# A change to a kernel

A Trainium2 kernel in raw Bass. Each change is traced through the code before it is run; then its result is given, and at the end why.

## The inputs

From the reference program:

~~~python
kernel_name = 'mk_adj_preln_d2_adj_r2_7977ea'
_drawn_inputs = setup_inputs
def setup_inputs(seed: int=0):
    np.random.seed(seed)
    _w = jnp.asarray
    def _rec_inputs():
        import jax
        import jax.numpy as jnp
        _gk = jax.random.key(seed)
        x = -0.0005207 + 1.001 * jax.random.normal(jax.random.fold_in(_gk, 1), (8192, 128), jnp.float32)
        _a = jax.random.bernoulli(jax.random.fold_in(_gk, 2), 0.000976562, (8192, 8192))
        adj = _a.astype(jnp.int32)
        return (x, adj)
    x, adj = _rec_inputs()
    def _L0_gnn_setup():
        import jax, jax.numpy as jnp
        import numpy as np
        N, D, H = (4096, 128, 128)
        KEEP_RATIO = 0.5
        TEMP = 1.0
        COS_EPS = 0.0001
        NEG = -9000000000000000.0
        def _cos_normalize(x):
            n = jnp.linalg.norm(x, axis=-1, keepdims=True)
            return x / jnp.maximum(n, COS_EPS)
        key = jax.random.key(seed)
        k1, k2, k3, k4 = jax.random.split(key, 4)
        features = jax.random.normal(k1, (N, D), dtype=jnp.float32)
        adj = jax.random.randint(k2, (N, N), 0, 2, dtype=jnp.int32)
        Wq = jax.random.normal(k3, (H, D), dtype=jnp.float32) * 0.001
        Wk = jax.random.normal(k4, (H, D), dtype=jnp.float32) * 0.001
        return {'features': features, 'adj': adj, 'Wq': Wq, 'Wk': Wk}
    _L0_gnn_all = _L0_gnn_setup()
    _L0_gnn_in = {k: v for k, v in _L0_gnn_all.items() if k in ('Wq', 'Wk')}
    del _L0_gnn_all
    def _L1_gnn_setup():
        import jax, jax.numpy as jnp
        import numpy as np
        N = 4096
        D_IN = 128
        D_OUT = 128
        NEG_INF = -9000000000000000.0
        key = jax.random.key(seed)
        k1, k2, k3, k4 = jax.random.split(key, 4)
        node_features = jax.random.normal(k1, (N, D_IN), dtype=jnp.float32)
        adjacency_matrix = jax.random.randint(k2, (N, N), 0, 2, dtype=jnp.int32)
        W = jax.random.normal(k3, (D_OUT, D_IN), dtype=jnp.float32) / np.sqrt(D_IN)
        b_W = jnp.zeros((D_OUT,), dtype=jnp.float32)
        a_vec = jax.random.normal(k4, (2 * D_OUT,), dtype=jnp.float32) / np.sqrt(2 * D_OUT)
        b_a = jnp.zeros((1,), dtype=jnp.float32)
        return {'node_features': node_features, 'adjacency_matrix': adjacency_matrix, 'W': W, 'b_W': b_W, 'a_vec': a_vec, 'b_a': b_a}
    _L1_gnn_all = _L1_gnn_setup()
    _L1_gnn_in = {k: v for k, v in _L1_gnn_all.items() if k in ('W', 'b_W', 'a_vec', 'b_a')}
    del _L1_gnn_all
    return {'x': x, 'adj': adj, 'L0_gnn_Wq': _L0_gnn_in['Wq'], 'L0_gnn_Wk': _L0_gnn_in['Wk'], 'L1_gnn_W': _L1_gnn_in['W'], 'L1_gnn_b_W': _L1_gnn_in['b_W'], 'L1_gnn_a_vec': _L1_gnn_in['a_vec'], 'L1_gnn_b_a': _L1_gnn_in['b_a']}
def setup_inputs(seed=0):
    import zlib
    import numpy as np
    out = dict(_drawn_inputs(seed))
    spreads = {'L1_gnn_b_W': (0.0, 0.1)}
    factors = {}
    for name, (base, spread) in spreads.items():
        noise = np.random.default_rng([zlib.crc32(name.encode()), seed]).standard_normal(out[name].shape)
        drawn = base * np.exp(spread * noise) if base else spread * noise
        out[name] = jnp.asarray(drawn.astype(out[name].dtype))
    for name, factor in factors.items():
        out[name] = (out[name] * factor).astype(out[name].dtype)
    return out
~~~

## The kernel

This version passes the check below. Parts that the changes do not touch are left out, as marked.

~~~python
import concourse.bass as bass
from concourse import mybir
from contextlib import ExitStack
class Chain:
    def __init__(self, eng, sem):
        self.eng, self.sem, self.at, self.n = eng, sem, 0, 0
    def __call__(self, instruction):
        self.n += 1
        instruction.then_inc(self.sem, 1)
        self.eng.wait_ge(self.sem, self.at + self.n)
    def add(self, instruction):
        self.n += 1
# ... lines 13 to 17 left out
        self.start, self.first, self.per = self.at + self.n, first, per
        self.at, self.n = self.start + (i - first) * per, 0
    def ended(self, end):
        assert self.n == self.per, (self.n, self.per)
        self.at, self.n = self.start + (end - self.first) * self.per, 0
def peel(eng, link, first, end, body):
    before = link.n if link else 0
    body(first, True)
    per = link.n - before if link else 0
    with eng.Fori(first + 1, end) as i:
# ... lines 28 to 30 left out
    if link:
        link.ended(end)
def adjacency_layers(nc, x, adj, wq, wk, w, b_w, a_vec, b_a, out):
    fp32, fp16, bf16, i32, fp8 = mybir.dt.float32, mybir.dt.float16, mybir.dt.bfloat16, mybir.dt.int32, mybir.dt.float8e4
    ALU, ACT, AX = mybir.AluOpType, mybir.ActivationFunctionType, mybir.AxisListType
    N, D = x.shape
    P = 128
# ... lines 38 to 49 left out
    S, K = 24, 5
    QT, C = 8, 27
    NQ = T // QT
    SPAN = ((0, 4), (2, 8), (5, 11), (8, 14), (12, 18), (15, 21), (18, 24), (21, 27))
    GIVEN = (range(0, 4), range(4, 8), range(8, 11), range(11, 14), range(14, 18), range(18, 21), range(21, 24), range(24, 27))
    SETS = ((range(0, 2), range(2, 4)), (range(4, 6), range(6, 8)), (range(8, 11),), (range(11, 14),),
            (range(14, 16), range(16, 18)), (range(18, 21),), (range(21, 24),), (range(24, 27),))
    MOST, WIDE = 4, 6 * P
    SLOTS = K + MOST
    PAIRED = [(end - first) for first, end in SPAN]
    AT1, MASKS1 = 8, 10
    GR1, CR1 = 7, 28
    RN, ONE = D, D + 1
    ROW = D + 2
    CODE, ID, OFF, REC = D, D + S, D + S + 1, D + S + 2
# ... lines 65 to 84 left out
    def block_rows_of(tab, t, n):
        b, s = divmod(t, TB)
        return tab[1 + b * TB * P:1 + (b + 1) * TB * P, :].rearrange("(p s) c -> p s c", s=TB)[:, s:s + n, :]
    ctx = ExitStack()
    with ctx:
        def sb(name, shape, dt=fp32):
            return ctx.enter_context(nc.sbuf_tensor(name, shape, dt))
        def sem(name):
            return ctx.enter_context(nc.semaphore(name))
        ident, below, iota = sb("ident", [P, P]), sb("below", [P, P]), sb("iota", [P, WIDE], fp16)
# ... lines 95 to 98 left out
        edge_at = sb("edge_at", [P, C])
# ... lines 100 to 109 left out
        idx_own, idx_shared = sb("idx_own", [P, T, K], i32), sb("idx_shared", [P, NQ, C], i32)
# ... lines 111 to 165 left out
        expo.append(keyi[:, :].rearrange("p (a s) -> p a s", a=2))
# ... lines 167 to 170 left out
        ps = [ctx.enter_context(nc.psum_tensor(f"ps{i}", [P, 512], fp32))[:, :] for i in range(8)]
        keys_ps = ps[0:2]
        pv_ps, E_ps, second_ps, off_ps = ps[2:4], ps[4:6], ps[6], ps[7]
        off0_ps = ps[2]
        def spread(a, n):
            return a.unsqueeze(2).to_broadcast([P, a.shape[1], n])
        def repeat(a, n):
            return a.unsqueeze(1).to_broadcast([P, n, a.shape[1]])
# ... lines 179 to 187 left out
        def loads_sync(sp):
# ... lines 189 to 192 left out
            for k, m in enumerate((wq, wk, w)):
# ... lines 194 to 206 left out
            for p, tab in enumerate((tab0, tab1)):
                sp.dma_start(tab[0:1, :], edge_row[:, p, :]).then_inc(s_edge, 16)
        def constants_gpsimd(pool):
            link = Chain(pool, s_cpool)
            link(nc.gpsimd.memset(ident[:, :], 0.0))
            nc.gpsimd.affine_select(out=ident[:, :], in_=ident[:, :], compare_op=ALU.not_equal,
# ... lines 213 to 224 left out
            nc.gpsimd.iota(edge_at[:, :], [[P, C]], base=K, channel_multiplier=1,
# ... lines 226 to 233 left out
        def weights_tensor(pe):
            pe.wait_ge(s_const, 2)
            pe.wait_ge(s_w, 128)
            nc.tensor.transpose(ps[3][:, 0:D], wraw[:, 0:D], ident[:, :])
            nc.tensor.transpose(ps[3][:, D:2 * D], wraw[:, D:2 * D], ident[:, :])
            nc.tensor.matmul(ps[3][:, 2 * D:3 * D], wraw[:, D:2 * D], wraw[:, 0:D], start=True, stop=True).then_inc(s_wt, 1)
            nc.tensor.transpose(ps[7][:, 0:D], wraw[:, 2 * D:3 * D], ident[:, :])
            nc.tensor.matmul(ps[7][:, D:D + 2], wraw[:, 2 * D:3 * D], avec[:, :], start=True, stop=True)
            nc.tensor.matmul(ps[7][:, 2 * D:3 * D], column[0:1, 0:1].to_broadcast([1, P]), brow[0:1, 0:D], start=True, stop=True)
            pe.wait_ge(s_asum, 1)
            nc.tensor.matmul(ps[7][:, 3 * D:3 * D + 1], bcol[:, 0:1].to_broadcast([P, P]), asum[:, :], start=True, stop=False)
            nc.tensor.matmul(ps[7][:, 3 * D:3 * D + 1], column[0:1, 0:1].to_broadcast([1, P]), brow[0:1, D:D + 1], start=False,
                             stop=True).then_inc(s_wt, 1)
        def constants_vector(dve, link):
# ... lines 248 to 255 left out
            for u in range(QT):
                nc.vector.memset(shift[:, u:u + 1], P * SPAN[u][0] + 0.5).then_inc(s_cdve, 1)
# ... lines 258 to 260 left out
            for b in range(BITS):
                nc.vector.tensor_scalar(fold[:, b, :], ident[:, :], float(1 << (POS + b + ONE8)), None,
                                        ALU.mult).then_inc(s_cdve, 1)
        MADE = 2 + HR + 2 + QT + BITS
        def weights_vector(dve):
# ... lines 266 to 268 left out
            nc.vector.tensor_scalar(proj[:, 0:2 * D], ps[3][:, 0:2 * D], 1.0 / KEEP, None, ALU.mult).then_inc(s_wcopied, 1)
            nc.vector.tensor_scalar(proj[:, 2 * D:3 * D], ps[3][:, 2 * D:3 * D], KEEP ** -2, None,
                                    ALU.mult).then_inc(s_wcopied, 1)
            dve.wait_ge(s_wt, 2)
            nc.vector.tensor_copy(wa[:, :], ps[7][:, 0:ROW]).then_inc(s_wcopied, 1)
            nc.vector.tensor_copy(bias[:, :], ps[7][:, 2 * D:3 * D]).then_inc(s_wcopied, 1)
            nc.vector.tensor_copy(c0[:, :], ps[7][:, 3 * D:3 * D + 1]).then_inc(s_wcopied, 1)
        COPIED = 5
        class Second:
# ... lines 278 to 292 left out
                act.wait_ge(self.var, i + 1)
                if i >= 1:
                    act.wait_ge(self.stats, i)
                nc.scalar.activation(lnv[:, :], mv2[i % 2][:, :, 1], ACT.Ln, bias=eps[:, :]).then_inc(self.root, 1)
                act.wait_ge(self.root, 2 * i + 1)
                nc.scalar.activation(root0[:, :], lnv[:, :], ACT.Exp, scale=-0.5).then_inc(self.root, 1)
            def vector_stats(self, dve, link, i):
                dve.wait_ge(self.root, 2 * i + 2)
                link(nc.vector.tensor_tensor(newton[:, :], root0[:, :], root0[:, :], ALU.mult))
                link(nc.vector.scalar_tensor_tensor(out=newton[:, :], in0=mv2[i % 2][:, :, 1], scalar=EPS, in1=newton[:, :],
                                                    op0=ALU.add, op1=ALU.mult))
                link(nc.vector.tensor_scalar(newton[:, :], newton[:, :], -0.5, 1.5, ALU.mult, ALU.add))
                two = slice(2 * i, 2 * i + 2)
                link(nc.vector.tensor_tensor(rstd_all[:, two], newton[:, :], root0[:, :], ALU.mult))
                nc.vector.scalar_tensor_tensor(out=nb_all[:, two], in0=mv2[i % 2][:, :, 0], scalar=-1.0, in1=rstd_all[:, two],
                                               op0=ALU.mult, op1=ALU.mult).then_inc(self.stats, 1)
            def scalar_h(self, act, i):
                act.wait_ge(self.stats, i + 1)
                if i >= 1:
                    act.wait_ge(self.tr, i)
                for p in range(2):
                    t = 2 * i + p
                    last = nc.scalar.activation(h2[:, p, :], res[:, t, :], ACT.Relu, bias=nb_all[:, t:t + 1],
                                                scale=rstd_all[:, t:t + 1])
                    last.then_inc(self.h, 1)
            def tensor_tr(self, pe, i):
                pe.wait_ge(self.h, 2 * i + 2)
                if i >= 1:
                    pe.wait_ge(self.rows, 2 * i)
                for p in range(2):
                    last = nc.tensor.transpose(second_ps[:, p * D:(p + 1) * D], h2[:, p, :], ident[:, :])
                last.then_inc(self.tr, 1)
            def scalar_hT(self, act, i):
                act.wait_ge(self.tr, i + 1)
                if i >= 1:
                    act.wait_ge(self.pr, i)
                nc.scalar.activation(hT2[:, :], second_ps[:, 0:2 * D], ACT.Copy,
                                     accum_out=hsum[:, i:i + 1]).then_inc(self.hT, 1)
            def tensor_pr(self, pe, i):
                pe.wait_ge(self.hT, i + 1)
                for p in range(2):
                    last = nc.tensor.matmul(second_ps[:, p * 256:p * 256 + ROW], hT2[:, p * D:(p + 1) * D], wa[:, :],
                                            start=True, stop=True)
                last.then_inc(self.pr, 1)
            def scalar_rows(self, act, i):
                act.wait_ge(self.pr, i + 1)
                if i >= 1:
                    act.wait_ge(self.stored, 16 * i)
                got_ps = second_ps.rearrange("p (s c) -> p s c", s=2)
                nc.scalar.activation(tw[:, :, 0:D + 1], got_ps[:, :, 0:D + 1], ACT.Copy).then_inc(self.rows, 1)
                nc.scalar.activation(s1_all[:, 2 * i:2 * i + 2], got_ps[:, :, D + 1], ACT.Identity,
                                     bias=c0[:, :]).then_inc(self.rows, 1)
                act.wait_ge(self.rows, 2 * i + 2)
                act.dma_start(self.rows_at(tab1, 2 * i, 2), tw[:, :, :]).then_inc(self.stored, 16)
            def all_stored(self, eng):
                eng.wait_ge(self.stored, 16 * PAIRS)
        s_var, s_dev, s_n2, s_nrm = sem("t0_variances"), sem("t0_deviations"), sem("t0_norms2"), sem("t0_norms")
        s_ln, s_h, s_tr, s_hT = sem("t0_stats"), sem("t0_h"), sem("t0_transposed"), sem("t0_hT")
        s_qk, s_k, s_sq, s_rows, s_kp = sem("t0_qk"), sem("t0_k"), sem("t0_squares"), sem("t0_rows"), sem("t0_keys")
        s_tst, s_kc, s_res0 = [sem(f"t0_stored_{p}") for p in range(HR)], sem("t0_keys_copied"), sem("t0_residuals")
        s_free, s_n, s_off = sem("keys_free"), sem("spill_counts"), sem("spill_offsets")
        s_took = sem("spill_offsets_taken")
        s_R, s_E, s_Eev, s_idx = sem("owner_mask"), sem("owner_rows"), sem("owner_rows_copied"), sem("shared_idx_written")
        s_own, s_last = sem("own_idx_written"), sem("last_own_gathered")
        s_g = [[sem(f"{tag}_gathered_{q}") for q in range(GR)] for tag in ("own", "spill")]
        s_prod, s_red, s_ex = sem("l0_products"), sem("l0_scores"), sem("l0_weights")
        s_dg, s_W, s_pv, s_fin = sem("l0_diag"), sem("l0_spill_weights"), sem("l0_weighted"), sem("l0_finished")
        s_ch0, s_flagT, s_flag, s_miss = sem("l0_chain"), sem("flag_transposed"), sem("flag_set"), sem("flag_columns")
        second = Second("second", block_rows_of)
        pos[0] = 0
        R1 = [take(WIDE) for _ in range(4)]
        mask = [take(WIDE // 2).bitcast(bf16) for _ in range(MASKS1)]
        sc = [take(K + WIDE) for _ in range(2)]
        WT = [take(WIDE).rearrange("p (s c) -> p s c", c=P) for _ in range(2)]
        outb = [take(D) for _ in range(4)]
        assert pos[0] <= RING * PIECE
        pos[0] = g_at
        GO = [take(K * ROW).rearrange("p (s c) -> p s c", s=K) for _ in range(GR1)]
        GS = take(CR1 * ROW).rearrange("p (s c) -> p s c", s=CR1)
        rest = [h2[:, p, :] for p in range(2)]
# ... lines 373 to 379 stand in the diff
        s_R1 = sem("l1_owner_mask")
        s_go = [*s_g[0], *s_g[1][0:GR1 - GR]]
        go_before = [16 * K * len(range(q, T, GR)) for q in range(GR)]
        go_before[(T - 1) % GR] -= 16 * (K - 3)
        go_before += [16 * sum(len(GIVEN[t % QT]) for t in range(q, T, GR)) for q in range(GR)]
        s_gs = [sem(f"l1_spill_gathered_{u}") for u in range(QT)]
        s_T, s_sc, s_ex1, s_tr1 = sem("l1_edge_scores"), sem("l1_scores"), sem("l1_exp"), sem("l1_weights_transposed")
        s_WT, s_dg1, s_pv1, s_rows1 = sem("l1_spill_weights"), sem("l1_diag"), sem("l1_weighted"), sem("l1_rows")
        s_out = [sem(f"l1_stored_{q}") for q in range(4)]
        def span(t):
            first, end = SPAN[t % QT]
            return first, end - first
        def runs(t):
            g, n = C * (t // QT) + GIVEN[t % QT][0], len(GIVEN[t % QT])
            a = min(n, CR - g % CR)
            return [(0, a, g % CR)] + ([(a, n, 0)] if a < n else [])
        def shared(t, c):
            v = t if c in GIVEN[t % QT] else t - 1
            return v, K + c - GIVEN[v % QT][0], (C * (t // QT) + c) % CR
        def paired(t):
            return sum(PAIRED) * (t // QT) + sum(PAIRED[0:t % QT])
        def sets(t):
            return sum(map(len, SETS)) * (t // QT) + sum(map(len, SETS[0:t % QT]))
        def made(t):
            return 2 * t + sum(len(runs(v)) for v in range(t))
        def red(t):
# ... lines 406 to 416 stand in the diff
        def lists_sync(sp):
            for t in range(T):
                sp.wait_ge(s_rows1, t + 1)
                sp.dma_start(out_b[t // TB, t % TB], outb[t % 4]).then_inc(s_out[t % 4], 16)
            for q in range(4):
                sp.wait_ge(s_out[q], 16 * (T // 4))
        def lists_gpsimd(pool):
            second.all_stored(pool)
            for t in range(T):
                (h, u), q = divmod(t, QT), t % GR1
                if t >= GR1:
                    pool.wait_ge(s_pv1, t - GR1 + 1)
                for c in GIVEN[u]:
                    pool.indirect_dma_start(
                        out=GS[:, (C * h + c) % CR1, :], out_offset=None, in_=tab1,
                        in_offset=bass.IndirectOffsetOnAxis(ap=idx_shared[:, h, c:c + 1], axis=0),
                        bounds_check=None).then_inc(s_gs[u], 16)
                for s in range(K):
                    pool.indirect_dma_start(
                        out=GO[q][:, s, :], out_offset=None, in_=tab1,
                        in_offset=bass.IndirectOffsetOnAxis(ap=idx_own[:, t, s:s + 1], axis=0),
                        bounds_check=None).then_inc(s_go[q], 16)
        def lists_tensor(pe):
            pe.wait_ge(s_hm, 1)
            nc.tensor.matmul(mean_ps[:, 0:D], hmean[:, 0:1].to_broadcast([P, P]), wa[:, 0:D], start=True,
                             stop=True).then_inc(s_mean, 1)
# ... lines 443 to 453 stand in the diff
                p, (first, n) = t % 2, span(t)
                pe.wait_ge(s_ex1, t + 1)
                if t >= 1:
                    pe.wait_ge(s_WT, 2 * t)
                for c in range(n):
                    last = nc.tensor.transpose(WT_ps[c // 4][:, c % 4 * P:(c % 4 + 1) * P],
                                               sc[p][:, K + c * P:K + (c + 1) * P], ident[:, :])
                last.then_inc(s_tr1, 1)
            def weighted(t):
                p, q, h, (first, n) = t % 2, t % GR1, t // QT, span(t)
                pe.wait_ge(s_dg1, t + 1)
                pe.wait_ge(s_WT, 2 * t + 2)
                if t >= 2:
                    pe.wait_ge(s_rows1, t - 1)
                for s in range(K + n):
                    lhs = diag[p][:, s, :] if s < K else WT[p][:, s - K, :]
                    rhs = GO[q][:, s, :] if s < K else GS[:, (C * h + first + s - K) % CR1, :]
                    last = nc.tensor.matmul(out_ps[p][:, 0:ROW], lhs, rhs, start=s == 0, stop=s == K + n - 1)
                last.then_inc(s_pv1, 1)
            edge_scores(0)
            edge_scores(1)
            for t in range(T):
                transposes(t)
                if t + 2 < T:
                    edge_scores(t + 2)
                weighted(t)
        def lists_scalar(act):
            def copy_weights(t):
                p, (first, n) = t % 2, span(t)
                act.wait_ge(s_tr1, t + 1)
                if t >= 2:
                    act.wait_ge(s_pv1, t - 1)
                for b in range(2):
                    m = min(n - 4 * b, 4)
                    if m > 0:
                        last = nc.scalar.copy(WT[p][:, 4 * b:4 * b + m, :],
                                              WT_ps[b][:, 0:m * P].rearrange("p (s c) -> p s c", s=m))
                        last.then_inc(s_WT, 1 if n > 4 else 2)
            def own_weights(t):
                p, (first, n) = t % 2, span(t)
                act.wait_ge(s_sc, t + 1)
                nc.scalar.activation(sc[p][:, 0:K + n * P], sc[p][:, 0:K + n * P], ACT.Exp,
                                     bias=negm[:, p:p + 1]).then_inc(s_ex1, 1)
                act.wait_ge(s_ex1, t + 1)
                if t >= 2:
                    act.wait_ge(s_pv1, t - 1)
                for s in range(K):
                    last = nc.scalar.activation(diag[p][:, s, :], ident[:, :], ACT.Copy, scale=sc[p][:, s:s + 1])
                last.then_inc(s_dg1, 1)
            for t in range(AT1):
                masks1_scalar(act, t)
            for t in range(T + 1):
                if t >= 1:
                    copy_weights(t - 1)
                if t < T:
                    own_weights(t)
                if t + AT1 < T:
                    masks1_scalar(act, t + AT1)
        def lists_vector(dve):
            link = Chain(dve, s_ch1)
            def finish(t):
                p = t % 2
                link(nc.vector.scalar_tensor_tensor(out=rest[p], in0=meanb[:, :], scalar=none_all[:, t:t + 1],
                                                    in1=res[:, t, :], op0=ALU.mult, op1=ALU.add))
                link.add(nc.vector.tensor_tensor(rest[p], rest[p], bias[:, :], ALU.add))
                dve.wait_ge(s_pv1, t + 1)
                d = share[:, p:p + 1]
                link(nc.vector.tensor_scalar(d, out_ps[p][:, ONE:ONE + 1], none_all[:, t:t + 1], None, ALU.add))
                link(nc.vector.reciprocal(d, d))
                link(nc.vector.tensor_tensor(d, d, some_all[:, t:t + 1], ALU.mult))
                if t >= 4:
                    dve.wait_ge(s_out[t % 4], 16 * (t // 4))
                nc.vector.scalar_tensor_tensor(out=outb[t % 4], in0=out_ps[p][:, 0:D], scalar=d, in1=rest[p],
                                               op0=ALU.mult, op1=ALU.add).then_inc(s_rows1, 1)
            dve.wait_ge(second.hT, PAIRS)
            nc.vector.tensor_reduce(hmean[:, :], hsum[:, :], AX.X, ALU.add).then_inc(s_hm, 1)
            dve.wait_ge(s_mean, 1)
            link(nc.vector.tensor_scalar(meanb[:, :], mean_ps[:, 0:D], 1.0 / N, None, ALU.mult))
            for t in range(T):
                p, q, (first, n) = t % 2, t % GR1, span(t)
                s1 = s1_all[:, t:t + 1]
                m = mask[t % MASKS1]
                dve.wait_ge(s_T, t + 1)
                dve.wait_ge(s_R1, 2 * t + 2)
                if t >= 2:
# ... lines 539 to 552 stand in the diff
                link(nc.vector.scalar_tensor_tensor(out=whole, in0=whole, scalar=LEAK, in1=whole, op0=ALU.mult,
                                                    op1=ALU.max))
                link(nc.vector.tensor_reduce(negm[:, p:p + 1], whole, AX.X, ALU.max))
                nc.vector.tensor_scalar(negm[:, p:p + 1], negm[:, p:p + 1], -1.0, None, ALU.mult).then_inc(s_sc, 1)
                if t >= 2:
                    finish(t - 2)
            finish(T - 2)
            finish(T - 1)
        pos[0] = 0
        wide = take(N)
        e_d = take(N)
        adj_d = e_d.bitcast(i32)
        e_t = e_d.rearrange("p (t c) -> p t c", t=T)
        feat = take(T * ROW).rearrange("p (t c) -> p t c", t=T)
        e_c, pT = [take(512) for _ in range(2)], [take(512) for _ in range(2)]
        kT, own_d, out_d = take(D), take(D), take(D)
        CH = N // 512
        NL = 8
        class Dense:
            def __init__(self, tag, over):
                self.over = over
                self.feat, self.row = sem(f"{tag}_feat"), sem(f"{tag}_row")
                self.wide_ps, self.wide, self.adj = sem(f"{tag}_wide_ps"), sem(f"{tag}_wide"), sem(f"{tag}_adj")
                if over:
                    self.stored = sem(f"{tag}_stored")
                else:
                    self.x, self.own, self.kept = sem(f"{tag}_x"), sem(f"{tag}_own"), sem(f"{tag}_keys_kept")
                    self.k_ps, self.kT = sem(f"{tag}_k_ps"), sem(f"{tag}_kT")
                self.scores, self.exp, self.masked = sem(f"{tag}_scores"), sem(f"{tag}_exp"), sem(f"{tag}_masked")
                self.blocks, self.blocks_sb, self.summed = sem(f"{tag}_blocks"), sem(f"{tag}_blocks_sb"), sem(f"{tag}_summed")
                self.rows, self.chain = sem(f"{tag}_rows"), sem(f"{tag}_chain")
            def sync(self, sp):
                tab = tab1 if self.over else tab0
                if not self.over:
                    for b in range(NB):
                        sp.dma_start(kp_tab[b * TB * P:(b + 1) * TB * P, :].rearrange("(p s) c -> p s c", s=TB),
                                     owner[:, b * TB:(b + 1) * TB, 0:D]).then_inc(self.kept, 16)
                    sp.wait_ge(self.kept, 16 * NB)
                    for b in range(NL):
                        sp.dma_start(res[:, b * 8:(b + 1) * 8, :], x_t[:, b * 8:(b + 1) * 8, :]).then_inc(self.x, 16)
                for b in range(NL):
                    sp.dma_start(feat[:, b * 8:(b + 1) * 8, :], rows_of(tab, b * 8, 8)).then_inc(self.feat, 16)
                if self.over:
                    sp.dma_start(e_d[0:1, :], tab1[1:N + 1, D:D + 1].rearrange("n o -> o n"),
                                 allow_slow_non_contiguous=True).then_inc(self.row, 16)
                sp.wait_ge(self.wide, CH)
                kp_t = kp_tab.rearrange("(t p) c -> t p c", p=P)
                def tile(t, first):
                    if not first:
                        sp.wait_ge(self.rows, t)
                    sp.dma_start(adj_d, adj_t[bass.ds(t, 1)].rearrange("o p c -> (o p) c")).then_inc(self.adj, 16)
                    if self.over:
                        sp.wait_ge(self.rows, t + 1)
                        sp.dma_start(out_t[bass.ds(t, 1)].rearrange("o p c -> (o p) c"), out_d).then_inc(self.stored, 16)
                    else:
                        sp.dma_start(own_d, kp_t[bass.ds(t, 1)].rearrange("o p c -> (o p) c")).then_inc(self.own, 16)
                peel(sp, None, 0, T, tile)
                sp.wait_ge(self.rows, T)
                if self.over:
                    sp.wait_ge(self.stored, 16 * T)
            def tensor(self, pe):
                pe.wait_ge(self.row, 16 if self.over else NL)
                for c in range(CH):
                    if c >= 2:
                        pe.wait_ge(self.wide, c - 1)
                    if self.over:
                        last = nc.tensor.matmul(ps[c % 2], column[0:1, 0:1].to_broadcast([1, P]), e_d[0:1, c * 512:(c + 1) * 512], start=True, stop=True)
                    else:
                        for s in range(4):
                            last = nc.tensor.transpose(ps[c % 2][:, s * P:(s + 1) * P], e_t[:, 4 * c + s, :], ident[:, :])
                    last.then_inc(self.wide_ps, 1)
                pe.wait_ge(self.wide, CH)
                pe.wait_ge(self.feat, 16 * NL)
                def tile(t, first):
                    if not self.over:
                        pe.wait_ge(self.own, 16 * (t + 1))
                        nc.tensor.transpose(ps[7][:, 0:P], own_d, ident[:, :]).then_inc(self.k_ps, 1)
                        pe.wait_ge(self.kT, t + 1)
                        for c in range(CH):
                            if not first or c >= 4:
                                pe.wait_ge(self.exp, CH * t + c - 3)
                            nc.tensor.matmul(ps[c % 4], kT, wide[:, c * 512:(c + 1) * 512], start=True,
# ... lines 635 to 637 left out
                    def add_up(c):
                        pe.wait_ge(self.blocks_sb, CH * t + c + 1)
                        for s in range(4):
                            last = nc.tensor.matmul(ps[6][:, 0:D], pT[c % 2][:, s * P:(s + 1) * P], feat[:, 4 * c + s, 0:D],
                                                    start=c == 0 and s == 0, stop=c == CH - 1 and s == 3)
                        last.then_inc(self.summed, 1)
                    for c in range(CH):
                        pe.wait_ge(self.masked, t + 1 if self.over else CH * t + c + 1)
                        for s in range(4):
                            a = c * 512 + s * P
                            last = nc.tensor.transpose(ps[4 + c % 2][:, s * P:(s + 1) * P], e_d[:, a:a + P], ident[:, :])
# ... lines 649 to 654 left out
            def scalar(self, act):
                def tile(t, first):
# ... lines 657 to 659 left out
                    else:
                        for c in range(CH):
# ... lines 662 to 664 left out
                            nc.scalar.activation(e_c[c % 2], ps[c % 4], ACT.Exp).then_inc(self.exp, 1)
                    for c in range(CH):
# ... lines 667 to 669 left out
                        nc.scalar.copy(pT[c % 2], ps[4 + c % 2]).then_inc(self.blocks_sb, 1)
                peel(act, None, 0, T, tile)
                act.wait_ge(self.rows, T)
            def vector(self, dve):
# ... lines 674 to 680 left out
                for c in range(CH):
                    dve.wait_ge(self.wide_ps, c + 1)
                    nc.vector.tensor_copy(wide[:, c * 512:(c + 1) * 512], ps[c % 2]).then_inc(self.wide, 1)
# ... lines 684 to 689 left out
                def first_layer(t, first):
                    dve.wait_ge(self.k_ps, t + 1)
                    nc.vector.tensor_copy(kT, ps[7][:, 0:P]).then_inc(self.kT, 1)
# ... lines 693 to 706 left out
                    nc.vector.scalar_tensor_tensor(out=row(res, t), in0=ps[6][:, 0:D], scalar=den_d, in1=row(res, t),
                                                   op0=ALU.mult, op1=ALU.add).then_inc(self.rows, 1)
                def second_layer(t, first):
                    s1 = s1_all[:, bass.ds(t, 1)]
# ... lines 711 to 713 left out
                    link(nc.vector.tensor_scalar(e_d, e_d, s1, None, ALU.add))
# ... lines 715 to 723 left out
                    nc.vector.scalar_tensor_tensor(out=out_d, in0=ps[6][:, 0:D], scalar=den_d, in1=row(res, t),
# ... lines 725 to 768 left out
        def lag(t):
            return next(n for end, n in LAGS if t < end)
# ... lines 771 to 779 left out
        with nc.Block() as block:
# ... lines 781 to 789 left out
            def _(pool):
# ... lines 791 to 804 left out
                def gather_own(t, first, end, landed):
                    pool.wait_ge(s_own, t // 2 + 1)
                    for s in range(first, end):
# ... lines 808 to 811 left out
                def gather_shared(t):
                    pool.wait_ge(s_idx, t + 1)
                    for c in GIVEN[t % QT]:
                        pool.indirect_dma_start(
                            out=Gc[:, (C * (t // QT) + c) % CR, :], out_offset=None, in_=tab0,
# ... lines 817 to 829 left out
            def _(pe):
                def transposes(b):
# ... lines 832 to 834 left out
                    for s in range(TB):
                        last = nc.tensor.transpose(ps[2 + 4 * (b % 2)][:, s * D:(s + 1) * D], hst[b % HR][:, s, 0:D],
                                                   ident[:, :])
                    last.then_inc(s_tr, 1)
                def project(b):
# ... lines 840 to 842 left out
                    for f in range(2):
                        if b >= 1:
                            pe.wait_ge(s_sq, 2 * (b - 1) + f + 1)
                        for s in range(2):
                            last = nc.tensor.matmul(ps[4 + f][:, s * 256:(s + 1) * 256], hT[b % 2][:, 2 * f + s, :],
# ... lines 848 to 851 left out
                    for s in range(TB):
                        last = nc.tensor.matmul(ps[3 + 4 * (b % 2)][:, s * D:(s + 1) * D], hT[b % 2][:, s, :],
                                                proj[:, 2 * D:3 * D], start=True, stop=True)
                    last.then_inc(s_k, 1)
                def folds(t, first=0, end=PIECES):
# ... lines 857 to 860 left out
                    for f in range(first, end):
# ... lines 862 to 868 left out
                def offsets(to, i):
# ... lines 870 to 872 left out
                    for v in range(u + 1):
                        last = nc.tensor.matmul(to, column[:, 0:1].to_broadcast([P, P]), spill[:, q, v:v + 2],
                                                start=False, stop=v == u)
                    last.then_inc(s_off, 1)
                def owners(t):
# ... lines 878 to 880 left out
                    for g, chunks in enumerate(SETS[t % QT], sets(t)):
                        if g >= 2:
                            pe.wait_ge(s_Eev, g - 1)
                        for k, c in enumerate(chunks):
                            of = [w for w in (t, t + 1) if w <= v and c in range(*SPAN[w % QT])]
                            for w in of:
                                at = c - SPAN[w % QT][0]
                                last = nc.tensor.matmul(E_ps[g % 2][:, k * REC:(k + 1) * REC], R[w % 2][:, at * P:(at + 1) * P],
                                                        owner[:, w, :], start=w == of[0], stop=w == of[-1])
                        last.then_inc(s_E, 1)
                def weighted(t):
# ... lines 892 to 896 left out
                    for j in range(n):
                        v, s, e = shared(t, SPAN[t % QT][0] + j)
# ... lines 899 to 903 left out
                def weighted_last(t):
# ... lines 905 to 907 left out
                    for j in range(n):
                        v, s, e = shared(t, SPAN[t % QT][0] + j)
                        nc.tensor.matmul(pv_ps[p][:, 0:ROW], W[p][j], Gc[:, e, :], start=j == 0, stop=False)
                    for part, (a, b) in enumerate(((0, 3), (3, K))):
# ... lines 912 to 958 left out
                nc.tensor.matmul(keys_ps[0][0:1, 0:P], st[:, 4:5], ident[:, :], start=True, stop=True).then_inc(s_flagT, 1)
# ... lines 960 to 973 left out
            def _(act):
# ... lines 975 to 984 left out
                def copy_hT(b):
# ... lines 986 to 988 left out
                    nc.scalar.copy(hT[b % 2], ps[2 + 4 * (b % 2)].rearrange("p (s c) -> p s c", s=TB)).then_inc(s_hT, 1)
                def squares(b):
                    for f in range(2):
# ... lines 992 to 994 left out
                        nc.scalar.activation(qksq[b % 2][:, 4 * f:4 * f + 4, :],
                                             ps[4 + f].rearrange("p (s c) -> p s c", s=4), ACT.Square).then_inc(s_sq, 1)
                def copy_keys(b):
                    act.wait_ge(s_k, b + 1)
                    nc.scalar.copy(owner[:, TB * b:TB * b + TB, 0:D],
                                   ps[3 + 4 * (b % 2)].rearrange("p (s c) -> p s c", s=TB)).then_inc(s_kc, 1)
# ... lines 1001 to 1014 left out
                def copy_owners(t):
                    if t >= GR:
                        act.wait_ge(s_W, paired(t - GR + 1))
                    for g, chunks in enumerate(SETS[t % QT], sets(t)):
                        act.wait_ge(s_E, g + 1)
                        n, e = len(chunks), (C * (t // QT) + chunks[0]) % CR
                        of = E_ps[g % 2][:, 0:n * REC].rearrange("p (s c) -> p s c", s=n)
                        a = min(n, CR - e)
                        last = nc.scalar.copy(Ec[:, e:e + a, :], of[:, 0:a, :])
                        if a < n:
                            last = nc.scalar.copy(Ec[:, 0:n - a, :], of[:, a:n, :])
                        last.then_inc(s_Eev, 1)
                def scores(t, first, end):
                    p, q = t % 2, t % GR
                    for s in range(first, end):
                        if s in (0, 3):
                            act.wait_ge(s_prod, made(t) + 1 + s // 3)
                        if s >= K:
                            for k, (a, b, e) in enumerate(runs(t)):
# ... lines 1034 to 1042 left out
                def slots(t):
                    return K + len(GIVEN[t % QT])
# ... lines 1045 to 1050 left out
                def diags(t):
# ... lines 1052 to 1054 left out
                    for s in range(K):
                        last = nc.scalar.activation(diag[t % DR][:, s, :], ident[:, :], ACT.Copy, scale=weight[t % 4][:, s:s + 1])
# ... lines 1057 to 1114 left out
                def last_scores(t, first, end, n):
                    act.wait_ge(s_prod, made(t) + n)
                    for s in range(first, end):
                        if s < K:
                            norm_of = G[t % GR][:, s, RN:RN + 1]
                        else:
                            norm_of = Gc[:, shared(t, GIVEN[t % QT][s - K])[2], RN:RN + 1]
                        nc.scalar.activation(prod[t % 2][:, s, :], prod[t % 2][:, s, :], ACT.Copy, scale=norm_of,
                                             accum_out=score[t % 2][:, s:s + 1]).then_inc(s_red, 1)
                def last_exps(t, first, end, had, n):
# ... lines 1125 to 1128 left out
                    nc.scalar.activation(weight[t % 4][:, first:end], score[t % 2][:, first:end], ACT.Exp).then_inc(s_ex, 1)
                def last_diags(t, first, end, n):
                    act.wait_ge(s_ex, t + n)
                    act.wait_ge(s_pv, t - DR + 1)
                    for s in range(first, end):
                        last = nc.scalar.activation(diag[t % DR][:, s, :], ident[:, :], ACT.Copy, scale=weight[t % 4][:, s:s + 1])
# ... lines 1135 to 1163 left out
            def _(dve):
# ... lines 1165 to 1213 left out
                def decode(i):
# ... lines 1215 to 1218 left out
                    sub = link.add(nc.vector.tensor_tensor(left[0], flat, wi[:, :], ALU.subtract))
# ... lines 1220 to 1222 left out
                    for r in range(ROUNDS):
# ... lines 1224 to 1229 left out
                        if r < ROUNDS - 1:
                            link.wait(bit)
                            sub = link.add(nc.vector.tensor_tensor(left[r + 1], left[r], tbit[r][:, :].bitcast(fp32),
                                                                   ALU.subtract))
# ... lines 1234 to 1241 left out
                def compact(i):
# ... lines 1243 to 1262 left out
                    of = spill[:, q, 1 + u:3 + u]
                    nc.vector.tensor_scalar(of, cnt_all[:, two], -float(K), 0.0, ALU.add, ALU.max).then_inc(s_n, 1)
# ... lines 1265 to 1268 left out
                    link.add(nc.vector.tensor_scalar(reach[:, two], of, -0.5 * OUT, 0.5 * OUT, ALU.mult, ALU.add))
                    link.add(nc.vector.scalar_tensor_tensor(out=middle[:, two], in0=of, scalar=-0.5, in1=shift[:, u:u + 2],
                                                            op0=ALU.mult, op1=ALU.add))
                def offsets(of, i):
                    two = slice(2 * i, 2 * i + 2)
                    dve.wait_ge(s_off, i + 1)
                    link(nc.vector.tensor_copy(owner[:, two, OFF], of))
                    nc.vector.tensor_tensor(middle[:, two], middle[:, two], of, ALU.subtract).then_inc(s_took, 1)
                def select(t):
                    h = t // QT
                    dve.wait_ge(s_Eev, sets(t + 1))
                    for a, b, e in runs(t):
                        c, f = GIVEN[t % QT][0] + a, e + b - a
                        link.add(nc.vector.tensor_tensor(sel[:, a:b], edge_at[:, c:c + b - a], Ec[:, e:f, OFF], ALU.subtract))
                    n = len(GIVEN[t % QT])
# ... lines 1284 to 1289 left out
                    c = GIVEN[t % QT][0]
# ... lines 1291 to 1308 left out
                def spill_weights(t):
# ... lines 1310 to 1313 left out
                    for j in range(PAIRED[t % QT]):
                        v, s, e = shared(t, SPAN[t % QT][0] + j)
# ... lines 1316 to 1354 left out
                for t in range(-1, T):
# ... lines 1356 to 1380 left out
                    if t == T - 2:
# ... lines 1382 to 1391 left out
                        for u in range(QT):
                            link.add(nc.vector.tensor_scalar(checks[:, 3 + u:4 + u], checks[:, 3 + u:4 + u],
                                                             float(P * SPAN[u][1]), None, ALU.is_gt))
                            link.add(nc.vector.tensor_scalar(checks[:, 3 + QT + u:4 + QT + u], checks[:, 3 + QT + u:4 + QT + u],
                                                             float(P * SPAN[u][0]), None, ALU.is_lt))
                        for c, bound in enumerate((float(HALF) - 1, 0.0, 0.0)):
# ... lines 1398 to 1401 left out
                def last_own_products(t, first, end, landed, n):
                    dve.wait_ge(landed, n)
                    nc.vector.tensor_tensor(prod[t % 2][:, first:end, :], G[t % GR][:, first:end, 0:D],
                                            repeat(owner[:, t, 0:D], end - first), ALU.mult).then_inc(s_prod, 1)
# ... lines 1406 to 1426 left out
def kernel(**inputs):
# ... lines 1428 to 1433 left out
    for name in _INS:
        a = _np.ascontiguousarray(inputs[name])
        arrays[f"in_{name}_dram"] = a
        args.append(nc.dram_tensor(f"in_{name}_dram", a.shape, _mybir.dt.from_np(a.dtype), kind="ExternalInput").ap())
    for i, (shape, dtype) in enumerate(_OUTS):
        dt = _mybir.dt.from_np(_np.dtype(dtype))
        args.append(nc.dram_tensor(f"out_{i}_dram", shape, dt, kind="ExternalOutput").ap())
# ... lines 1441 to 1443 left out
~~~

## The check

Each version is built for the chip and then run in the instruction-level simulator with its race detector on. The run must end, and the outputs must be finite and agree with the reference within bounds. A version can fail by a data race, a semaphore race, a deadlock, NaN or inf, wrong values, a read of memory that it has not written, or a refusal by the build. The simulator fills memory that was never written with NaN and refuses most reads of bytes that still belong to an earlier tile.

## Change 1, to the kernel above

~~~diff
--- before.py
+++ after.py
@@ -373,7 +373,7 @@
         ends = cand[:, :, :, :].rearrange("p a r s -> p (a r s)")[:, 0:T].rearrange("p (q u) -> p q u", u=QT)
         assert pos[0] - g_at <= (GR * K + CR) * ROW + CR * REC
         negm, share = sb("negm", [P, 2]), sb("share", [P, 2])
-        T_ps, WT_ps, out_ps = (ps[0], ps[7]), ps[2:4], ps[4:6]
+        T_ps, WT_ps, out_ps = (ps[0], ps[7], ps[1], ps[6]), ps[2:4], ps[4:6]
         mean_ps = ps[5]
         s_taken = sem("l1_edge_scores_taken")
         s_hm, s_mean, s_ch1 = sem("mean_h"), sem("mean_row"), sem("l1_chain")
@@ -406,11 +406,20 @@
             return K * t + C * (t // QT) + GIVEN[t % QT][0]
         def spilled(t):
             return 16 * sum(len(GIVEN[v % QT]) for v in range(t % GR, t + 1, GR))
+        def pieces(t):
+            first, end = SPAN[t % QT]
+            new = GIVEN[t % QT][0]
+            out = [(new - first, end - first, t % 4, 0)]
+            if new > first:
+                out.insert(0, (0, new - first, (t - 1) % 4, first - GIVEN[(t - 1) % QT][0]))
+            return out
+        def taken(t):
+            return sum(len(pieces(v)) for v in range(t))
         def masks1_scalar(act, t):
             first, n = span(t)
             r, m = R1[t % 4][:, 0:n * P], mask[t % MASKS1][:, 0:n * P]
             if t >= MASKS1:
-                act.wait_ge(s_taken, 2 * (t - MASKS1 + 1))
+                act.wait_ge(s_taken, taken(t - MASKS1 + 1))
             nc.scalar.activation(r, iota[:, 0:n * P], ACT.Abs, bias=middle[:, t:t + 1]).then_inc(s_R1, 1)
             act.wait_ge(s_R1, 2 * t + 1)
             nc.scalar.activation(m, r, ACT.Relu, bias=reach[:, t:t + 1], scale=OUT).then_inc(s_R1, 1)
@@ -443,11 +452,11 @@
             def edge_scores(t):
                 (h, u), (first, n) = divmod(t, QT), span(t)
                 pe.wait_ge(s_gs[u], 16 * len(GIVEN[u]) * (h + 1))
-                if t >= 1:
-                    pe.wait_ge(s_taken, 2 * t)
-                for c in range(n):
-                    last = nc.tensor.matmul(T_ps[c // 4][:, c % 4 * P:(c % 4 + 1) * P],
-                                            GS[:, (C * h + first + c) % CR1, D:D + 1].to_broadcast([P, P]), ident[:, :],
+                if t >= 4:
+                    pe.wait_ge(s_taken, taken(t - 2))
+                for e, c in enumerate(GIVEN[u]):
+                    last = nc.tensor.matmul(T_ps[t % 4][:, e * P:(e + 1) * P],
+                                            GS[:, (C * h + c) % CR1, D:D + 1].to_broadcast([P, P]), ident[:, :],
                                             start=True, stop=True)
                 last.then_inc(s_T, 1)
             def transposes(t):
@@ -539,14 +548,11 @@
                     dve.wait_ge(s_tr1, t - 1)
                     dve.wait_ge(s_dg1, t - 1)
                 link.wait(link.n)
-                for b in range(2):
-                    w = min(n - 4 * b, 4) * P
-                    if w > 0:
-                        a = K + 4 * b * P
-                        last = nc.vector.scalar_tensor_tensor(out=sc[p][:, a:a + w], in0=T_ps[b][:, 0:w], scalar=s1,
-                                                              in1=m[:, 4 * b * P:4 * b * P + w], op0=ALU.add, op1=ALU.subtract)
-                        last.then_inc(s_taken, 1 if n > 4 else 2)
-                dve.wait_ge(s_taken, 2 * t + 2)
+                for a, b, bank, e in pieces(t):
+                    of = T_ps[bank][:, e * P:(e + b - a) * P]
+                    nc.vector.scalar_tensor_tensor(out=sc[p][:, K + a * P:K + b * P], in0=of, scalar=s1,
+                                                   in1=m[:, a * P:b * P], op0=ALU.add, op1=ALU.subtract).then_inc(s_taken, 1)
+                dve.wait_ge(s_taken, taken(t + 1))
                 dve.wait_ge(s_go[q], go_before[q] + 16 * K * (t // GR1 + 1))
                 link(nc.vector.tensor_scalar(sc[p][:, 0:K], GO[q][:, 0:K, D], s1, None, ALU.add))
                 whole = sc[p][:, 0:K + n * P]
~~~

### Trace

1. The hunks in order.
- Hunk 1: `T_ps` grows from (ps[0], ps[7]) to (ps[0], ps[7], ps[1], ps[6]).
- Hunk 2: adds `pieces(t)` and `taken(t)`; the ScalarE wait on `s_taken` becomes `taken(t - MASKS1 + 1)`; touches `mask`.
- Hunk 3: `edge_scores` writes only the chunks of `GIVEN[u]`, into `T_ps[t % 4]`; its wait becomes `taken(t - 2)` for t >= 4.
- Hunk 4: VectorE reads one or two pieces from banks t % 4 and (t - 1) % 4, each adding 1 to `s_taken`, then waits for `taken(t + 1)`.

2. `pieces` by hand, as (a, b, bank, e), with chunks read.
- u=0: span 0..4, new 0: (0,4,t%4,0) only.
- u=1: first 2, new 4, end 8: (0,2,prev,2), (2,6,own,0). Tile 0 wrote chunks 0..3 at e 0..3, so e 2,3 hold chunks 2,3.
- u=2: first 5, new 8: (0,3,prev,1), (3,6,own,0). Tile 1 holds 4..7; e 1..3 are 5,6,7.
- u=3: first 8, new 11: (0,3,prev,0), (3,6,own,0).
- u=4: first 12, new 14: (0,2,prev,1), (2,6,own,0). Tile 3 holds 11..13; e 1,2 are 12,13.
- u=5: first 15, new 18: (0,3,prev,1): 15,16,17 out of 14..17.
- u=6: first 18, new 21: (0,3,prev,0). u=7: first 21, new 24: (0,3,prev,0), own 24..26.
In every row `SPAN[u][1]` equals the end of `GIVEN[u]`, so the own piece has exactly `len(GIVEN[u])` chunks. No read touches a column that was not written. The largest extent is 4 * 128 = 512 fp32, one bank.

3. Do the values match the old ones? The old code put chunk `first + c` of `GS` slot `(C*h + first + c) % CR1` at `sc` column K + c*P. The new code puts the same chunk at K + a*P onward, with `m[:, a*P:b*P]` aligned to it. A previous-bank piece exists only for u >= 1, so tile t - 1 has the same h and the same `GS` slots. The numbers are unchanged.

4. Counts on `s_taken`. Pieces per tile are 1,2,2,2,2,2,2,2, 15 per group of 8. taken(1)=1, taken(2)=3, taken(3)=5, taken(8)=15, taken(9)=16, taken(10)=18. T = 8192/128 = 64, so taken(64)=120, against 128 before. Each instruction adds 1, all from VectorE, and `dve.wait_ge(s_taken, taken(t + 1))` holds the engine at each tile's end. Every waited value is a tile boundary, met only by the completion of all pieces of tiles below it. The three printed waits on `s_taken` are all converted.

5. Read after write in PSUM. VectorE at tile t passes `dve.wait_ge(s_T, t + 1)`. The increment sits on the last matmul of `edge_scores(t)`. The Trainium skill, "PSUM — Partial Sum Buffer", states that matmuls start and complete in program order, so all chunks of tile t have landed. Tile t - 1's bank was covered by the wait for `s_T >= t` one trip earlier.

6. Can TensorE overwrite a bank still being read? `edge_scores(t)` writes bank t % 4, last written for tile t - 4 and read by tiles t - 4 and t - 3. The wait `taken(t - 2)` covers tiles 0..t - 3. For t=4: taken(2)=3, tiles 0 and 1 done, bank 0 free. For t=9: taken(7)=13, tiles 0..6 done; bank 1 was read by tiles 5 and 6. For t=63: taken(61), tile 60 done; bank 3 was read by 59 and 60. VectorE may meanwhile be, once `edge_scores(t - 1)` is done, at tile t - 1, reading (t - 1) % 4 and (t - 2) % 4. None equals t % 4, so two engines never meet in one bank.

7. First writes, t < 4, have no `s_taken` wait. The removed wait was `s_taken >= 2 * t` for t >= 1, which guarded reuse of two banks; tiles 0..3 now each take a fresh bank. Who used ps[1] and ps[6] before? ps[6] is `second_ps`: TensorE writes it, ScalarE reads it in `scalar_hT` and `scalar_rows`. The last read precedes `act.wait_ge(self.rows, 2 * i + 2)` and the store that raises `stored`. `lists_gpsimd` begins with `second.all_stored(pool)`, then issues the gathers, and `edge_scores(0)` waits on `s_gs[0]`. That chain orders every `second_ps` read before any edge-score matmul. ps[1] is `keys_ps[1]`, a layer-0 buffer whose readers are in lines left out; the same chain runs through `res`, which `scalar_h` reads for every tile after layer 0 finished it. ps[1] and ps[6] differ from `WT_ps` (2, 3), `out_ps` (4, 5) and `mean_ps` (5).

8. Several `start=True` matmuls in one bank. Each carries `start=True, stop=True` and accumulates nothing. The Trainium skill, "PSUM — Partial Sum Buffer", says the first-matmul flag clears bits and leaves data, so earlier chunks stay readable.

9. `GS` ordering. `edge_scores(t)` now reads only chunks of `GIVEN[u]`, exactly what `s_gs[u] >= 16 * len(GIVEN[u]) * (h + 1)` covers. `weighted(t)` reads chunks of tiles t - 1 and t, whose waits TensorE passed earlier. Overwrite: the gather for tile t waits `s_pv1 >= t - 6`; with 28 slots and 27 chunks per group, chunk c of group h replaces chunk c - 1 of group h - 1 (chunk 26 of group h - 2 for c=0). For t=8, c=1..3 replace chunks 0..2, read by tiles 0 and 1; the wait is `s_pv1 >= 2`. The edge-score reads come earlier in TensorE order than those `weighted` calls. Can two rounds mix on `s_gs[u]`? Tile t + 8's gathers need `weighted(t + 1)`, which follows `edge_scores(t)`.

10. `mask` reuse. `masks1_scalar(t)` writes `mask[t % 8]`, last read by tile t - 8. `taken(t - 7)` covers tiles 0..t - 8; for t=8 it is 1, tile 0's single piece.

11. Deadlock? TensorE order is `transposes(t)`, `edge_scores(t + 2)`, `weighted(t)`. `edge_scores(t + 2)` needs taken(t), tiles up to t - 1, already implied by `s_ex1 >= t + 1` in `transposes(t)`. The old wait needed tile t + 1, so the new one is strictly weaker. The ScalarE wait covers the same tiles as before. No cycle can be added.

12. Legality and neighbours. Each `scalar_tensor_tensor` has one PSUM tensor input, an SBUF mask, an SBUF pointer scalar and an fp32 SBUF output, all from partition 0. The two pieces write disjoint `sc` columns. The later read of `whole` follows the self-wait on `s_taken`. `link.wait(link.n)` and the waits on `s_tr1` and `s_dg1` still precede the writes to `sc[p]`.

13. Weighing. Indices, counts and values agree throughout. The riskiest new access is the matmul into `T_ps[t % 4]` while the bank serves as the previous bank of tile t - 3; `pe.wait_ge(s_taken, taken(t - 2))` closes it. The first writes to ps[1] and ps[6] are ordered through `second.all_stored(pool)`. The version is expected to pass.

Verdict before the run: it passes the check (chance of passing: 88 in 100).

### Result

The version passed the check.

## Why change 1 passed

A near version failed with a data race:

~~~text
PsumBankConflict: PSUM bank conflict (core 0): PE WRITE(ps1) and the earlier DVE READ(ps1) both use PSUM bank 1, partitions 0-31, and nothing orders them: the earlier instruction is DVE instruction #3120 and engine PE is only synchronized with DVE instructions through #3118.
[cut]
~~~

From that version to this one:

~~~diff
--- before.py
+++ after.py
@@ -407,13 +407,10 @@
         def spilled(t):
             return 16 * sum(len(GIVEN[v % QT]) for v in range(t % GR, t + 1, GR))
-        TR = 16
         def pieces(t):
-            (h, u), out = divmod(t, QT), []
-            for j, c in enumerate(range(*SPAN[u])):
-                e = (C * h + c) % TR
-                if out and e % 4 and e == out[-1][2] + out[-1][1] - out[-1][0]:
-                    out[-1][1] = j + 1
-                else:
-                    out.append([j, j + 1, e])
+            first, end = SPAN[t % QT]
+            new = GIVEN[t % QT][0]
+            out = [(new - first, end - first, t % 4, 0)]
+            if new > first:
+                out.insert(0, (0, new - first, (t - 1) % 4, first - GIVEN[(t - 1) % QT][0]))
             return out
         def taken(t):
@@ -456,9 +453,8 @@
                 (h, u), (first, n) = divmod(t, QT), span(t)
                 pe.wait_ge(s_gs[u], 16 * len(GIVEN[u]) * (h + 1))
-                if t >= 2:
-                    pe.wait_ge(s_taken, taken(t - 1))
-                for c in GIVEN[u]:
-                    e = (C * h + c) % TR
-                    last = nc.tensor.matmul(T_ps[e // 4][:, e % 4 * P:(e % 4 + 1) * P],
+                if t >= 4:
+                    pe.wait_ge(s_taken, taken(t - 2))
+                for e, c in enumerate(GIVEN[u]):
+                    last = nc.tensor.matmul(T_ps[t % 4][:, e * P:(e + 1) * P],
                                             GS[:, (C * h + c) % CR1, D:D + 1].to_broadcast([P, P]), ident[:, :],
                                             start=True, stop=True)
@@ -553,6 +549,6 @@
                     dve.wait_ge(s_dg1, t - 1)
                 link.wait(link.n)
-                for a, b, e in pieces(t):
-                    of = T_ps[e // 4][:, e % 4 * P:(e % 4 + b - a) * P]
+                for a, b, bank, e in pieces(t):
+                    of = T_ps[bank][:, e * P:(e + b - a) * P]
                     nc.vector.scalar_tensor_tensor(out=sc[p][:, K + a * P:K + b * P], in0=of, scalar=s1,
                                                    in1=m[:, a * P:b * P], op0=ALU.add, op1=ALU.subtract).then_inc(s_taken, 1)
~~~

The exposed place is the matmul into `T_ps[t % 4]`, since a bank can be read twice: by its own tile and, through `(t - 1) % 4`, by the next (a tile with u=0 has no such piece). One tile owns one bank, and `pe.wait_ge(s_taken, taken(t - 2))` covers tiles up to t - 3, the last reader of bank t % 4. Tiles t - 2 and t - 1, the latter of which VectorE may still be reading, use only the other three banks.

The near version placed chunks at `e = (C * h + c) % TR` in bank `e // 4`, so neighbouring tiles shared banks, and `taken(t - 1)` left tile t - 1's reads unordered. Chunks 8..10 (tile 2) and chunk 11 (tile 3) all fall in `T_ps[2]`, which is ps[1]. `edge_scores(3)` waits only through tile 1, while tile 2 reads chunks 8..10 there. This is likely the pair in the message, PE WRITE(ps1) against DVE READ(ps1) #3120; the message names no tile. Tiles 0 to 2 write banks that no unordered read touches.

The rule comes from the Trainium skill, "PSUM — Partial Sum Buffer": two engines in one bank and quadrant collide even on disjoint columns, so the guard goes by bank. The message agrees. No chip run is shown for either version (not run).

The trace in hindsight. Step 6 decided it: it listed the readers of bank t % 4 as tiles t - 4 and t - 3, matched them to `taken(t - 2)`, and showed that concurrent VectorE reads fall in other banks. Step 10 has wrong numbers: the kernel sets `AT1, MASKS1 = 8, 10`, so the slot is `mask[t % 10]`, last read by tile t - 10, and the wait is `taken(t - 9)`, covering tiles 0..t - 10; it first applies at t=10, where it is 1. Its conclusion, that the wait covers the last reader, still holds. Step 7 rested on left-out lines: the layer-0 readers of `keys_ps[1]` are not printed, and their ordering through `res` was inferred. Step 12 relied on the Chain's `wait`, also left out. The pass with the race detector on settles both for the simulator only.

To carry over. When matmul outputs are kept in PSUM for a later tile to reread, map every tile's writes and reads to banks and check that TensorE's wait covers the last reader of the whole bank. A ring of column slots that crosses tile boundaries inside a bank can be clean by address and still collide.
